# A change to a kernel

A Trainium2 kernel in raw Bass. Each change is traced through the code before it is run; then its result is given, and at the end why.

## The inputs

The reference program's inputs, by name, type and shape:

~~~text
x: float32 [4, 1024, 256]
ctx_1024: float32 [4, 77, 256]
mask_Bx1xSxS2_if1: int32 [4, 1, 1024, 77]
L0_attn_Wq: float32 [256, 256]
L0_attn_Wk: float32 [256, 256]
L0_attn_Wv: float32 [256, 256]
L0_attn_Wf1: float32 [256, 16]
L0_attn_Wf2: float32 [16, 256]
L0_attn_Wg: float32 [256, 16]
L0_attn_Wo1: float32 [256, 16]
L0_attn_Wo2: float32 [16, 256]
L0_attn_ln_w: float32 [256]
L0_attn_Wout: float32 [256, 256]
L0_xattn_Wq: float32 [256, 256]
L0_xattn_Wk: float32 [256, 256]
L0_xattn_Wv: float32 [256, 256]
L0_xattn_Wo: float32 [256, 256]
L0_xattn_bo: float32 [256]
L0_ffn_centroids: float32 [8, 256]
L0_ffn_routing_bias: float32 [8]
L0_ffn_Wfc_r: float32 [8, 1024, 256]
L0_ffn_Wproj_r: float32 [8, 256, 1024]
L0_ffn_Wfc_sh: float32 [2, 1024, 256]
L0_ffn_Wproj_sh: float32 [2, 256, 1024]
~~~

## The kernel

This version passes the check below. Parts that the changes do not touch are left out, as marked.

~~~python
from contextlib import ExitStack
import concourse.bass as bass
from concourse import mybir
F32 = mybir.dt.float32
I32 = mybir.dt.int32
ALU = mybir.AluOpType
ACT = mybir.ActivationFunctionType
AX = mybir.AxisListType
B, N, D = 4, 1024, 256
H, HD = 16, 16
SK = 77
NSH, NR, F = 2, 8, 1024
NE = NSH + NR
P = 128
KC = D // P
FG = F // P
W = B * P
TILES = N // P
QH = 4
HV, HC = 8, 4
CH = 2
NV = 2 * CH
NCH = 32
SB = CH * NCH
NSB = N // SB
R = P // SB
Q = P // NCH
O_FIRST = (3 * N - N) // 3
KEEP = O_FIRST // SB
FIRST_BOUND = O_FIRST // P
RING = 4
EH = HD + NV
QK = 2
MAX_PASSES = W // P
LN_EPS = 1e-5
NORM_EPS = 1e-12
# ... lines 37 to 43 stand in the diff
LAY_KEPT = LAY + 2 * CH
KC_SLOTS = W_COL, K_COL, V_COL, E_COL, XK_COL = range(5)
EXPERTS = range(NE)
LATE = NE - 5
STEP = 8
ROUTE = 25
def decoder_layer(nc, x, xT, ctxT, mask, wkv, wqr, wf1, wf2, wg, wo1, wo2, ln_w, wout,
                  cqT, ckT, cvT, coT, cbo, centT, rbias, wfcT, wpT, out):
    with ExitStack() as ctx:
        def sb(name, shape, dt=F32):
            return ctx.enter_context(nc.sbuf_tensor(name, shape, dt))
        def sem(name):
# ... lines 56 to 68 stand in the diff
        low_rank = sb("low_rank", [4 * HD + 1, D])
        w_f2, w_o2, c_bo = low_rank[0:HD], low_rank[2 * HD:3 * HD], low_rank[4 * HD:4 * HD + 1]
# ... lines 71 to 98 left out
        o_rows = sb("o_rows", [P, B, D])
        rt = sb("rt", [P, B, 2 * NR])
# ... lines 101 to 113 stand in the diff
        fc = sb("fc", [P, 2, KC, F])
# ... lines 115 to 125 stand in the diff
        xf1T = sb("xf1T", [HD, P])
        graw = sb("graw", [P, H])
# ... lines 128 to 144 left out
        SE = sb("SE", [P, RING, HV, EH])
        oprod = sb("oprod", [P, 2, CH, HV, EH])
# ... lines 147 to 171 stand in the diff
        LN_GATE, LN_1, LN_2, LN_3 = range(4)
        xT_v = xT.rearrange("b (c p) t -> p c b t", p=P)
# ... lines 174 to 193 left out
        def _(sp):
# ... lines 195 to 224 left out
            def period(p, m=None, f=None, load=None, bound=False, stored=None, ahead=R, stores=(None,) * R):
                def xt(j):
                    if j < ahead:
                        load_xt(p * R + (j + 2))
                def used(tile, i):
                    if tile is not None:
                        next_expert(tile, i)
                def outputs(j):
                    if stores[j] is not None:
                        store_o(stores[j])
                xt(0)
                used(f, LATE)
                if load is not None:
                    next_tile(load)
                used(f, LATE + 1)
                if not bound:
                    xt(1)
                used(f, LATE + 2)
                outputs(0)
                used(f, LATE + 3)
                used(f, LATE + 4)
                used(m, 0)
                if bound:
                    xt(1)
                used(m, 1)
                used(m, 2)
                if f is not None:
                    store_tile(f)
                used(m, 3)
                if bound:
                    if stored is not None:
                        store_tile(stored)
                    for e in EXPERTS[4:8]:
                        used(m, e)
                outputs(1)
                if not bound:
                    used(m, 4)
                elif m < TILES - 1:
                    used(m, 8)
                    used(m, 9)
# ... lines 265 to 272 left out
            sp.dma_start(hT[:, 2].rearrange("p (c n) -> p c n", c=KC), chunked(ckT)).then_inc(ctx_in, 16)
            sp.dma_start(hT[:, 3].rearrange("p (c n) -> p c n", c=KC), chunked(cvT)).then_inc(ctx_in, 16)
            load_xt(1)
            load_tile(0)
            for dst, src in ((c_q[:, :, :], cqT), (c_o[:, :, :], coT), (cent[:, :, 0], centT), (cent[:, :, 1], centT), (w_o1[:, :, :], wo1), (w_out[:, :, :], wout)):
                sp.dma_start(dst, chunked(src)).then_inc(xattn_w_in, 16)
            sp.dma_start(w_o2, wo2).then_inc(xattn_w_in, 16)
            sp.dma_start(c_bo, row(cbo)).then_inc(xattn_w_in, 16)
            sp.dma_start(r_bias[:, 1], row(rbias)).then_inc(xattn_w_in, 16)
# ... lines 282 to 289 stand in the diff
            period(6, 5, load=6, bound=True, stores=(12, 13))
            period(7, 6, load=7, bound=True, stored=5, ahead=0, stores=(14, 15))
            period(8, 7, bound=True, stored=6, ahead=0)
            store_tile(7)
            sp.wait_ge(out_stored, 16 * TILES + 1)
        @block.tensor
        def _(pe):
            mm = nc.tensor.matmul
# ... lines 298 to 352 left out
            def scores(m):
                for b in range(B):
                    for two in range(2):
                        if b:
                            pe.wait_ge(sc_sb, m * (2 * B) + (2 * b + two - 1))
                        for half in range(2):
                            for j in range(2):
                                rows = slice(QK * HD * (2 * two + j), QK * HD * (2 * two + j + 1))
# ... lines 361 to 370 left out
            def weigh_values(m, b):
                pe.wait_ge(eT_sb, m * (4 * B) + (4 * b + 4))
                for h in range(H):
                    rows = slice(h % 8 // 2 * 2 * HD, (h % 8 // 2 + 1) * 2 * HD)
# ... lines 375 to 403 left out
            def shared(m, e, between=lambda: None):
                par = e % 2
# ... lines 406 to 423 left out
                if e == 0:
                    pe.wait_ge(acc_sb, m * 2 + 1)
# ... lines 426 to 429 left out
                    ins = down(g)
                ins.then_inc(expert_used[par], 1)
# ... lines 432 to 476 stand in the diff
                    i = mm(ps[:, ACC + b // 2, (b % 2) * D:(b % 2 + 1) * D], twice[:, :], x2f[:, b], start=False, stop=b % 2 == 1)
                i.then_inc(acc_ps, 1)
# ... lines 479 to 488 stand in the diff
                    if q < preps:
                        prepare(p * R + (q // CH + 1), q % CH)
                def banks_read(q):
                    done = p * Q + (min(q, preps - 1) + CH + 1)
                    pe.wait_ge(kv_sb, min(done, NSB * CH) if isinstance(p, int) else done)
                def start():
                    if bound:
                        pe.wait_ge(gate_sb, m - FIRST_BOUND + 1)
# ... lines 497 to 524 left out
                if m is not None:
                    router(m)
                    shared(m, 0, lambda: places(m))
                    if bound and preps == Q:
                        pe.wait_ge(rt_sb, m + 1)
# ... lines 530 to 533 left out
                if upcoming is not None and not bound:
                    banks_read(3)
                    gate_rows(upcoming - FIRST_BOUND)
# ... lines 537 to 546 stand in the diff
                prepare(0, i)
            pe.wait_ge(ctx_in, 6 * 16)
            for half in range(KC):
# ... lines 550 to 552 left out
                i.then_inc(ctx_k_ps, 1)
            for b in range(B):
# ... lines 555 to 557 left out
                i.then_inc(ctx_v_ps, 1)
            pe.wait_ge(xattn_w_in, 10 * 16)
# ... lines 560 to 566 stand in the diff
            period(6, 5, bound=True, upcoming=6)
            period(7, 6, bound=True, preps=CH, upcoming=7)
            period(8, 7, bound=True, preps=0)
        @block.scalar
        def _(act):
            fn = nc.scalar.activation
# ... lines 573 to 616 left out
            def turn_weights(m, b):
                for q in range(H // QH):
                    act.wait_ge(eT_ps, m * (4 * B) + (4 * b + q + 1))
                    fn(eT[0:SK, q * QH:(q + 1) * QH].rearrange("k h g -> k (h g)"), ps[0:SK, TURNED[q], :], ACT.Copy
                       ).then_inc(eT_sb, 1)
            def weighed(m):
                for c in range(KC):
                    act.wait_ge(attT_ps, m * 2 + (c + 1))
                    fn(xtf[:, c], ps[:, WEIGHED[c], :], ACT.Copy).then_inc(attT_sb, 1)
            def router(m):
                out_of_banks(x2T, x2T_ps, x2T_sb, m)
# ... lines 628 to 639 stand in the diff
                    fn(hT[:, g % 4], ps[:, UP + g % 2, :], ACT.Gelu).then_inc(sh_gelu, 1)
                    if g == 3:
                        between()
# ... lines 643 to 701 stand in the diff
            def period(p, m=None, f=None, bound=False, preps=Q, upcoming=None):
                def prep(q):
                    if q < preps:
                        prepare(p * R + (q // CH + 1), q % CH)
                def start():
                    prep(0)
                    prep(1)
                    if bound:
                        project_rows(m - FIRST_BOUND)
                def attend():
                    if m is not None:
                        queries(m)
                        scores(m)
                def weigh():
                    if bound and upcoming is not None:
                        gate_rows(upcoming - FIRST_BOUND)
                    if m is not None:
                        exponentials(m, 0)
                        for b in range(B):
                            if b + 1 < B:
                                exponentials(m, b + 1)
                            turn_weights(m, b)
                        weighed(m)
                    if not bound:
                        prep(2)
                        prep(3)
                last_experts(f, (start, attend, weigh, lambda: None, lambda: None))
                if m is not None:
                    router(m)
                    shared(m, 0, lambda: weights(m))
                    if bound:
                        prep(2)
                        prep(3)
                    shared(m, 1)
                if upcoming is not None and not bound:
# ... lines 737 to 748 stand in the diff
            act.wait_ge(xattn_w_in, 10 * 16)
# ... lines 750 to 756 stand in the diff
            period(6, 5, bound=True, upcoming=6)
            period(7, 6, bound=True, preps=CH, upcoming=7)
            period(8, 7, bound=True, preps=0)
        @block.gpsimd
        def _(pool):
            tt = nc.gpsimd.tensor_tensor
            def rsqrt(kind, n):
                pool.wait_ge(ln_mv[kind], n * B + B)
# ... lines 765 to 770 stand in the diff
                kept = prep_of(sb_at) == PREP_KEPT
# ... lines 772 to 821 left out
            def prepare(sb_at, i, op):
# ... lines 823 to 829 stand in the diff
                    pool.wait_ge(step_done, base + (c * STEP + 4))
# ... lines 831 to 837 stand in the diff
                    tt(terms[:, :, :, NV], SE[:, (c - 1) % RING, :, 0:HD],
# ... lines 839 to 847 stand in the diff
                        for i, op in ops[n * len(ops) // left:(n + 1) * len(ops) // left]:
                            prepare(sb_at + 1, i, op)
            consts = 0
            def const(ins):
                nonlocal consts
                consts += 1
                ins.then_inc(pool_set, 1)
            def ordered():
                pool.wait_ge(pool_set, consts)
            memset, select = nc.gpsimd.memset, nc.gpsimd.affine_select
            for dst, value in ((ident[:, :], 0.0), (twice[:, :], 0.0), (before[:, :], 1.0), (ones[:, :], 1.0), (head_mask[:, :], 1.0),
# ... lines 859 to 865 stand in the diff
            const(select(out=ident[:, :], in_=ident[:, :], compare_op=ALU.not_equal, fill=1.0, base=0, pattern=[[-1, P]],
# ... lines 867 to 876 left out
            select(out=head_mask[:, :], in_=head_mask[:, :], compare_op=ALU.is_ge, fill=0.0, base=HD - 1, pattern=[[HD, 8]],
                   channel_multiplier=-1).then_inc(pool_const, 1)
# ... lines 879 to 898 stand in the diff
            red = nc.vector.tensor_reduce
            def due(t, first, count, at_once=1):
                return [i for i in range(count) if first + i // at_once == t]
            def layer_norm(t, at, kind, n, src, dst, ready=None):
                if t == at:
                    if ready is not None:
                        dve.wait_ge(*ready)
                    for b in range(B):
                        nc.vector.bn_stats(stats[:, b], src[:, b]).then_inc(ln_stats[kind], 1)
                    dve.wait_ge(ln_stats[kind], n * B + B)
                    dve.sem_inc(ln_seen[kind], 1)
                    for b in range(B):
                        nc.vector.bn_aggr(mv[:, b], stats[:, b]).then_inc(ln_mv[kind], 1)
                if t == at + 1:
                    dve.wait_ge(ln_rstd[kind], n * 2 + 2)
                    for b in range(B):
                        nc.vector.tensor_scalar(dst[:, b], src[:, b], mv[:, b, 0:1], rstd[:, b:b + 1], ALU.subtract, ALU.mult
                                                ).then_inc(ln_out[kind], 1)
# ... lines 917 to 934 left out
            def minima(t, m, at):
# ... lines 936 to 944 left out
            def shares(t, m, b, at):
# ... lines 946 to 952 left out
            def routing(m, part):
                raw_s, biased = rt[:, :, 0:NR], rt[:, :, NR:2 * NR]
                wide = lambda i: rone[:, i].unsqueeze(2).to_broadcast([P, B, NR])
                index = index8[:, :].unsqueeze(1).to_broadcast([P, B, NR])
                first_hot, second_hot = rbuf[:, 2], rbuf[:, 6]
                ts, copy = nc.vector.tensor_scalar, nc.vector.tensor_copy
                n = ROUTE_PARTS[part]
                def then(ins):
                    nonlocal n
                    n += 1
                    ins.then_inc(route, 1)
                def after():
                    dve.wait_ge(route, m * ROUTE + n)
# ... lines 966 to 988 left out
                if part == 4:
                    after()
                    tt(chosen[:, 0:B], first_hot, second_hot, ALU.add).then_inc(picked, 1)
                    then(tt(rbuf[:, 7], first_hot, second_hot, ALU.subtract))
                    after()
                    then(tt(rbuf[:, 7], rbuf[:, 7], raw_s, ALU.mult))
# ... lines 995 to 1026 stand in the diff
                if bound:
                    n = m - FIRST_BOUND
# ... lines 1029 to 1035 left out
                add_banks(t, at["resid"], x1[:, :, :], (wo_ps, m + 1), resid)
                layer_norm(t, at[LN_2], LN_2, m, x1[:, :, :], x2[:, :, :], (resid, m * 2 + 2))
# ... lines 1038 to 1045 stand in the diff
                    wide = src.unsqueeze(3).to_broadcast([P, src.shape[1], H, 2])
                    nc.vector.transpose(dst.rearrange("p n d -> p d n"), wide).then_inc(block_laid, 1)
                def by_d(src):
                    return src.rearrange("p (h d) -> p d h", h=H)
                dve.wait_ge(prep_pool, prep_before(sb_at + 1) if isinstance(sb_at, int) else sb_at * PREP + PREP)
                if later(sb_at):
                    dve.wait_ge(decayed, sb_at * NCH)
# ... lines 1053 to 1070 left out
            def steps(sb_at, keep, after=lambda t: None):
                base = sb_at * (NCH * STEP) + 2
# ... lines 1073 to 1112 left out
            def last_outputs(sb_at):
                n = sb_at - KEEP
                outputs(sb_at, NCH - 1)
                dve.wait_ge(o_sums, n * NCH + NCH)
                dve.wait_ge(o_stored, n * (CH * B * 16) + 1)
                for i in range(CH):
                    ins = nc.vector.transpose(otm[:, i].rearrange("p h a v -> p v (h a)"), osum[:, :, i].rearrange("p n v -> p v n"))
                ins.then_inc(o_ready, 1)
            def period(p, m=None, f=None, bound=False, keep=False):
                at = BOUND_AT if bound else FREE_AT
                def after(t):
# ... lines 1124 to 1129 stand in the diff
                    kept = keep and sb_at >= KEEP
                    steps(sb_at, kept, lambda t: after(j * SB + t))
                    if not isinstance(p, int) or sb_at + 1 < NSB:
                        lay_out(sb_at + 1)
                    if kept:
                        last_outputs(sb_at)
            for h in range(2):
                nc.vector.memset(SE[:, RING - 1, h * HC:(h + 1) * HC, 0:HD], 0.0).then_inc(step_done, 1)
# ... lines 1138 to 1143 left out
            for c in range(KC):
                dve.wait_ge(ctx_k_ps, c + 1)
                tt(keys[:, c], ps[:, UP + c, 0:B * SK].rearrange("p (b k) -> p b k", b=B).unsqueeze(2).to_broadcast([P, B, QK, SK]),
                   pair_mask[:, :].unsqueeze(1).unsqueeze(3).to_broadcast([P, B, QK, SK]), ALU.mult).then_inc(ctx_done, 1)
            for b in range(B):
                dve.wait_ge(ctx_v_ps, b // 2 * 2 + 2)
                for odd in range(2):
                    nc.vector.tensor_copy(
                        vals[:, b].rearrange("k (h o) d -> k o h d", o=2)[:, odd, :, odd * HD:(odd + 1) * HD],
                        ps[0:SK, ACC + b // 2, (b % 2) * D:(b % 2 + 1) * D].rearrange("k (h o d) -> k o h d", o=2, d=HD)[:, odd]
# ... lines 1154 to 1160 stand in the diff
            period(6, 5, bound=True, keep=True)
# ... lines 1162 to 1174 stand in the diff
           L0_ffn_Wproj_sh):
# ... lines 1176 to 1192 left out
    args = [nc.dram_tensor(k, a.shape, mybir.dt.from_np(a.dtype), kind="ExternalInput").ap() for k, a in arrays.items()]
    args.append(nc.dram_tensor("out_0", (TILES, P, B, D), F32, kind="ExternalOutput").ap())
    decoder_layer(nc, *args)
    r = run(nc, [arrays], core_ids=[0])
    rows = r.results[0]["out_0"].transpose(2, 0, 1, 3).reshape(B, N, D)
    return rows[:, np.argsort(order)]
~~~

## The check

Each version is built for the chip and then run in the instruction-level simulator with its race detector on. The run must end, and the outputs must be finite and agree with the reference within bounds. A version can fail by a data race, a semaphore race, a deadlock, NaN or inf, wrong values, a read of memory that it has not written, or a refusal by the build. The simulator fills memory that was never written with NaN and refuses most reads of bytes that still belong to an earlier tile. The race detector takes semaphore waits and drains, with what follows from them, as order. Queue order serves between TensorE's matmuls and transposes, except in the row-tile case below; on another engine it does not order a compute instruction's write after an earlier compute instruction's read, whatever the distance. It also counts as data races, when nothing orders them, two engines on one PSUM bank and 32-partition quadrant, reads included; two matmuls from different row tiles of one tiling mode into one bank and quadrant; and two Pool instructions in which different Q7 cores both read or both write the same 16 partitions, the cores being counted from each operand's start partition. A wait on an engine's compute instruction covers its earlier compute instructions. Most reads of SBUF or PSUM bytes last written under another tensor's name are refused, padding included.

## Change 1, to the kernel above

~~~diff
--- before.py
+++ after.py
@@ -37,7 +37,9 @@
 QSCALE = HD ** -0.5
 MASKED = 1e9 * QSCALE
 HUGE = 3e38
-FAR = 4096.0
+MAX_ALL = 2 * W // P + NR - 1
+REGION = MAX_ALL + 2
+MOVES = 2 * B
 PREP, PREP_KEPT = 42, 58
 PREP_FROM = 5
 LAY = CH + 2 * NV + 1
@@ -56,13 +58,12 @@
             return ctx.enter_context(nc.semaphore(name))
         ident, twice = sb("ident", [P, P]), sb("twice", [P, P])
         before, ones = sb("before", [P, P]), sb("ones", [P, P])
-        slots = sb("slots", [P, W + P])
         head_mask = sb("head_mask", [P, 8])
         pair_mask = sb("pair_mask", [P, QK])
         neg_half, neg_one, ln_eps = sb("neg_half", [P, H]), sb("neg_one", [P, H]), sb("ln_eps", [P, B])
         index8 = sb("index8", [P, NR])
-        pass_at = sb("pass_at", [1, MAX_PASSES])
-        lower = sb("lower", [1, NR + 1, NR])
+        pass_at = sb("pass_at", [P, MAX_PASSES])
+        lower = sb("lower", [P, NR + 1, NR])
         w_kv = sb("w_kv", [P, KC, 2 * D])
         w_q = sb("w_q", [P, KC, D])
         w_f1 = sb("w_f1", [P, KC, HD])
@@ -101,13 +102,17 @@
         rbuf = sb("rbuf", [P, 8, B, NR])
         rone = sb("rone", [P, 8, B])
         chosen = sb("chosen", [P, B + 1, NR])
-        w_tok = sb("w_tok", [P, B, NR])
-        neg_slot = sb("neg_slot", [P, B, NR])
-        over = sb("over", [1, NR, MAX_PASSES])
-        passes = sb("passes", [1, NR])
-        lterm = sb("lterm", [1, NR + 1, NR])
-        first_pass = sb("first_pass", [1, NR + 1])
+        w_tok = sb("w_tok", [P, 2, 2, B])
+        place = sb("place", [P, 2, B, NR])
+        over = sb("over", [P, NR, MAX_PASSES])
+        passes = sb("passes", [P, NR])
+        lterm = sb("lterm", [P, NR + 1, NR])
+        first_pass = sb("first_pass", [P, NR + 1])
+        first_row = sb("first_row", [P, NR])
+        row_of = sb("row_of", [P, 2, B])
+        rows = sb("rows", [P, 2, 2, B], I32)
         pass_base = sb("pass_base", [1, 1])
+        edges = sb("edges", [1, NR + 1])
         bounds = sb("bounds", [1, NR + 1], I32)
         x2f = sb("x2f", [P, B, D])
         x2T = xtf
@@ -115,11 +120,10 @@
         pj = sb("pj", [P, 2, FG, D])
         hT = sb("hT", [P, FG // 2, W])
         hR = hT[:, 0:2].rearrange("p a (g n) -> p (a g) n", n=P)
-        sel = sb("sel", [P, 2, B, P])
-        sel_w = sb("sel_w", [P, B, P])
-        selT = sb("selT", [P, B, P])
+        xg_rows = sb("xg_rows", [P, D])
         xg = sb("xg", [P, KC, P])
-        y = xg[:, :, :].rearrange("p c n -> p (c n)")
+        y = sb("y", [P, D])
+        y_back = sb("y_back", [P, 2, B, D])
         y_out = sb("y_out", [P, B, D])
         tiny = sb("tiny", [1, 1])
         xtp = sb("xtp", [P, KC, B, SB])
@@ -147,25 +151,29 @@
         osum = sb("osum", [P, NCH, CH, HV])
         otm = sb("otm", [P, CH, H, 2, HV])
         ps = ctx.enter_context(nc.psum_tensor("ps", [P, 8, 512], F32))
+        in_rows = [nc.dram_tensor(f"in_rows{i}", (REGION * P, D), F32, kind="Internal").ap() for i in range(2)]
+        out_rows = [nc.dram_tensor(f"out_rows{i}", (REGION * P, D), F32, kind="Internal").ap() for i in range(2)]
         ACC, UP, GATHER, A0, A1, PRE = 0, 2, 4, 5, 6, 7
         TURNED = UP, UP + 1, A0, A1
         WEIGHED = GATHER, PRE
         (attn_w_in, xattn_w_in, ctx_in, xt_in, expert_in0, expert_in1, tile_in, mask_in, o_stored, out_stored,
          pool_set, pool_const, dve_const, ctx_k_ps, ctx_v_ps, ctx_done, prep_a_ps, prep_b_ps, xf1_sb, fq_sb,
-         kv_sb, sum_seen, prep_pool, block_laid, block_seen, v_placed, step_done, decayed, o_terms, o_sums, o_ready,
-         cap_half, cap_done, x1T_ps, x1T_sb, q_ps, q_sb, sc_ps, sc_sb, capped, min_done, exp_done, eT_ps, eT_sb,
-         rden_done, shares_done, attT_ps, attT_sb, wo_ps, resid, x2T_ps, x2f_sb, x2T_sb, rt_ps, rt_sb, route,
-         w_done, picked, pos_ps, bounds_done, bounds_seen_pe, bounds_seen_act, gx_ps, gx_sb, xo1_ps, xo1_sb, gate_ps,
-         gate_sb, gated, wout_scaled, gT_ps, gT_sb, wout_ps, x_plus, sh_ps, sh_gelu, expert_used0, expert_used1, acc_ps,
-         acc_sb, warm, far_first, far_next, sel_first, sel_next, selw_done, gather_ps, xg_sb, up_ps, gelu_done, selT_ps, selT_sb, y_ps, y_sb) = map(sem, """
-            attn_w_in xattn_w_in ctx_in xt_in expert_in0 expert_in1 tile_in mask_in o_stored out_stored pool_set
-            pool_const dve_const ctx_k_ps ctx_v_ps ctx_done prep_a_ps prep_b_ps xf1_sb fq_sb kv_sb sum_seen
-            prep_pool block_laid block_seen v_placed step_done decayed o_terms o_sums o_ready cap_half cap_done x1T_ps
-            x1T_sb q_ps q_sb sc_ps sc_sb capped min_done exp_done eT_ps eT_sb rden_done shares_done attT_ps
-            attT_sb wo_ps resid x2T_ps x2f_sb x2T_sb rt_ps rt_sb route w_done picked pos_ps bounds_done bounds_seen_pe
-            bounds_seen_act gx_ps gx_sb xo1_ps xo1_sb gate_ps gate_sb gated wout_scaled gT_ps gT_sb wout_ps x_plus sh_ps
-            sh_gelu expert_used0 expert_used1 acc_ps acc_sb warm far_first far_next sel_first sel_next selw_done gather_ps xg_sb up_ps
-            gelu_done selT_ps selT_sb y_ps y_sb""".split())
+         kv_sb, sum_seen, prep_pool, block_laid, v_placed, step_done, decayed, o_terms, o_sums, o_ready,
+         cap_half, cap_done, x1T_ps, x1T_sb, q_ps, q_sb, sc_ps, sc_sb, capped, min_done, exp_done, eT_ps,
+         eT_sb, rden_done, shares_done, attT_ps, attT_sb, wo_ps, resid, x2T_ps, x2f_sb, x2T_sb, rt_ps, rt_sb,
+         route, w_done, picked, pos_ps, bounds_done, bounds_seen_pe, bounds_seen_act, gx_ps, gx_sb, xo1_ps,
+         xo1_sb, gate_ps, gate_sb, gated, wout_scaled, gT_ps, gT_sb, wout_ps, x_plus, sh_ps, sh_gelu,
+         expert_used0, expert_used1, acc_ps, acc_sb, warm, rows_done, scattered, xg_in, turn_ps, xg_sb, up_ps,
+         gelu_done, y_ps, y_sb, y_stored, y_complete, gathered, combined, rows_zeroed) = map(sem, """
+            attn_w_in xattn_w_in ctx_in xt_in expert_in0 expert_in1 tile_in mask_in o_stored out_stored
+            pool_set pool_const dve_const ctx_k_ps ctx_v_ps ctx_done prep_a_ps prep_b_ps xf1_sb fq_sb kv_sb
+            sum_seen prep_pool block_laid v_placed step_done decayed o_terms o_sums o_ready cap_half
+            cap_done x1T_ps x1T_sb q_ps q_sb sc_ps sc_sb capped min_done exp_done eT_ps eT_sb rden_done
+            shares_done attT_ps attT_sb wo_ps resid x2T_ps x2f_sb x2T_sb rt_ps rt_sb route w_done picked
+            pos_ps bounds_done bounds_seen_pe bounds_seen_act gx_ps gx_sb xo1_ps xo1_sb gate_ps gate_sb
+            gated wout_scaled gT_ps gT_sb wout_ps x_plus sh_ps sh_gelu expert_used0 expert_used1 acc_ps
+            acc_sb warm rows_done scattered xg_in turn_ps xg_sb up_ps gelu_done y_ps y_sb y_stored
+            y_complete gathered combined rows_zeroed""".split())
         expert_in, expert_used = (expert_in0, expert_in1), (expert_used0, expert_used1)
         ln_stats, ln_seen, ln_mv, ln_rstd, ln_out = ([sem(f"{what}{kind}") for kind in range(4)] for what in
                                                      ("stats", "stats_seen", "mv", "rstd", "norm"))
@@ -282,8 +290,12 @@
             sp.dma_start(lnw[:, :], ln_w.rearrange("(c p) -> p c", p=P), allow_slow_non_contiguous=True).then_inc(xattn_w_in, 16)
             load_expert(0)
             load_expert(1)
+            sp.wait_ge(pool_const, 1)
+            for i in range(2):
+                sp.dma_start(in_rows[i].rearrange("(p r) d -> p r d", p=P), o_rows[:, 0:1].to_broadcast([P, REGION, D])
+                             ).then_inc(rows_zeroed, 16)
             period(0, 0, load=1)
-            with sp.Fori(1, FIRST_BOUND - 1) as p:
+            for p in range(1, FIRST_BOUND - 1):
                 period(p, p, p - 1, load=p + 1)
             period(4, 4, 3, load=5)
             period(5, None, 4, stores=(10, 11))
@@ -432,45 +444,41 @@
             def load_bounds(m, experts):
                 pe.wait_ge(bounds_done, m + 1)
                 pe.sem_inc(bounds_seen_pe, 1)
-                edges = [pe.value_load(bounds[0:1, e - NSH:e - NSH + 1], min_val=0, max_val=TILES * NR * MAX_PASSES)
+                edges = [pe.value_load(bounds[0:1, e - NSH:e - NSH + 1], min_val=0, max_val=TILES * MAX_ALL)
                          for e in (*experts, experts[-1] + 1)]
                 return dict(zip(experts, zip(edges, edges[1:])))
+            def turn_rows():
+                for c in range(KC):
+                    i = nc.tensor.transpose(ps[:, UP, c * P:(c + 1) * P], xg_rows[:, c * P:(c + 1) * P], ident[:, :])
+                i.then_inc(turn_ps, 1)
+            def first_rows(m, lo):
+                pe.wait_ge(xg_in, (lo + (2 * m + 1)) * 16)
+                turn_rows()
             def routed(m, e, lo, hi):
                 par = e % 2
                 pe.wait_ge(expert_in[par], m * (16 * NE) + 32 * (e // 2 + 1))
-                pe.wait_ge(sel_first, m * NR + (e - NSH + 1))
                 with pe.If(lo < hi), pe.Fori(lo, hi) as n:
-                    pe.wait_ge(sel_next, n + 1)
-                    for c in range(KC):
-                        for b in range(B):
-                            i = mm(ps[:, GATHER, c * P:(c + 1) * P], x2f[:, b, c * P:(c + 1) * P], sel[:, par, b],
-                                   start=b == 0, stop=b == B - 1)
-                    i.then_inc(gather_ps, 1)
-                    pe.wait_ge(selw_done, n * B + B)
-                    for b in range(B):
-                        i = nc.tensor.transpose(ps[:, PRE, b * P:(b + 1) * P], sel_w[:, b], ident[:, :])
-                    i.then_inc(selT_ps, 1)
-                    pe.wait_ge(xg_sb, n + 1)
+                    pe.wait_ge(xg_sb, n + (m + 1))
                     for g in range(FG):
+                        if g == FG // 2:
+                            pe.wait_ge(y_sb, n + 1)
                         for c in range(KC):
                             i = mm(ps[:, UP + g // 4, g % 4 * P:(g % 4 + 1) * P], fc[:, par, c, g * P:(g + 1) * P], xg[:, c],
                                    start=c == 0, stop=c == KC - 1)
                         if g % 4 == 3:
                             i.then_inc(up_ps, 1)
-                    for c in range(KC):
-                        for g in range(FG):
-                            if c == 0 and g % 4 == 0:
-                                pe.wait_ge(gelu_done, n * 2 + (g // 4 + 1))
-                            i = mm(ps[:, UP + c, 0:P], hR[:, g], pj[:, par, g, c * P:(c + 1) * P],
-                                   start=g == 0, stop=g == FG - 1)
-                        i.then_inc(y_ps, 1)
-                    pe.wait_ge(selT_sb, n + 1)
-                    for c in range(KC):
-                        pe.wait_ge(y_sb, n * KC + (c + 1))
-                        for b in range(B):
-                            at = (b % 2) * D + c * P
-                            mm(ps[:, ACC + b // 2, at:at + P], selT[:, b], y[:, c * P:(c + 1) * P], start=False, stop=False)
+                    pe.wait_ge(gelu_done, n * 2 + 1)
+                    pe.wait_ge(xg_in, (n + (2 * m + 2)) * 16)
+                    turn_rows()
+                    pe.wait_ge(gelu_done, n * 2 + 2)
+                    for g in range(FG):
+                        i = mm(ps[:, UP + 1, 0:D], hR[:, g], pj[:, par, g], start=g == 0, stop=g == FG - 1)
+                    i.then_inc(y_ps, 1)
+                pe.wait_ge(y_ps, hi + 1)
                 pe.sem_inc(expert_used[par], 1)
+            def drained(m, hi):
+                pe.wait_ge(xg_sb, hi + (m + 1))
+                pe.wait_ge(y_sb, hi + 1)
             def residual(m):
                 pe.wait_ge(x2f_sb, m + 1)
                 for b in range(B):
@@ -479,10 +487,13 @@
             def last_experts(f, between):
                 bounds_of = load_bounds(f, EXPERTS[LATE:]) if f is not None else {}
                 for e, part in zip(EXPERTS[LATE:], between):
+                    if f is not None and e > LATE:
+                        drained(f, bounds_of[e][0])
                     part()
                     if f is not None:
                         routed(f, e, *bounds_of[e])
                 if f is not None:
+                    drained(f, bounds_of[NE - 1][1])
                     residual(f)
             def period(p, m=None, f=None, bound=False, preps=Q, upcoming=None):
                 def prep(q):
@@ -537,10 +548,13 @@
                 if m is not None:
                     own = EXPERTS[NSH:] if bound else EXPERTS[NSH:LATE]
                     bounds_of = load_bounds(m, own)
+                    first_rows(m, bounds_of[NSH][0])
                     for e in own:
                         routed(m, e, *bounds_of[e])
                 if bound:
+                    drained(m, bounds_of[NE - 1][1])
                     residual(m)
+            pe.sem_inc(y_ps, 1)
             pe.wait_ge(pool_const, 1)
             pe.wait_ge(attn_w_in, 5 * 16)
             for i in range(CH):
@@ -560,7 +574,7 @@
             pe.wait_ge(ctx_done, KC + 2 * B)
             period(0, 0)
             pe.wait_ge(wout_scaled, KC)
-            with pe.Fori(1, FIRST_BOUND - 1) as p:
+            for p in range(1, FIRST_BOUND - 1):
                 period(p, p, p - 1)
             period(4, 4, 3)
             period(5, None, 4, upcoming=5)
@@ -628,12 +642,14 @@
                 act.wait_ge(rt_ps, m + 1)
                 fn(rt[:, :, :].rearrange("g b e -> g (b e)"), ps[:, A0, 0:B * 2 * NR], ACT.Sigmoid).then_inc(rt_sb, 1)
                 act.wait_ge(ln_out[LN_2], m * B + B)
+                if m:
+                    act.wait_ge(scattered, m * (MOVES * 16))
                 fn(x2f[:, :, :].rearrange("g b d -> g (b d)"), x2[:, :, :].rearrange("g b d -> g (b d)"), ACT.Copy
                    ).then_inc(x2f_sb, 1)
             def weights(m):
                 act.wait_ge(route, m * ROUTE + 14)
-                fn(rone[:, 5], rone[:, 4], ACT.Sigmoid).then_inc(w_done, 1)
-                fn(rone[:, 6], rone[:, 4], ACT.Sigmoid, scale=-1.0).then_inc(w_done, 1)
+                fn(w_tok[:, m % 2, 0], rone[:, 4], ACT.Sigmoid).then_inc(w_done, 1)
+                fn(w_tok[:, m % 2, 1], rone[:, 4], ACT.Sigmoid, scale=-1.0).then_inc(w_done, 1)
             def shared(m, e, between=lambda: None):
                 for g in range(FG):
                     act.wait_ge(sh_ps, m * (2 * FG) + (e * FG + g + 1))
@@ -643,59 +659,54 @@
             def load_bounds(m, experts):
                 act.wait_ge(bounds_done, m + 1)
                 act.sem_inc(bounds_seen_act, 1)
-                edges = [act.value_load(bounds[0:1, e - NSH:e - NSH + 1], min_val=0, max_val=TILES * NR * MAX_PASSES)
-                         for e in (*experts, experts[-1] + 1)]
-                return dict(zip(experts, zip(edges, edges[1:])))
-            def select(e, at, far, far_count, done):
-                for b in range(B):
-                    fn(sel[:, e % 2, b], slots[:, at], ACT.Abs, bias=neg_slot[:, b, e - NSH:e - NSH + 1]).then_inc(far, 1)
-                act.wait_ge(far, far_count)
-                fn(sel[:, e % 2], sel[:, e % 2], ACT.Relu, scale=-1.0, bias=1.0).then_inc(done, 1)
-            def select_first(m, e, n):
-                count = m * NR + (e - NSH)
-                act.wait_ge(sel_first, count)
-                act.wait_ge(sel_next, n + 1)
-                select(e, slice(0, P), far_first, count * B + B, sel_first)
+                edges = [act.value_load(bounds[0:1, e - NSH:e - NSH + 1], min_val=0, max_val=TILES * MAX_ALL)
+                         for e in (NSH, *experts, experts[-1] + 1)]
+                return edges[0], dict(zip(experts, zip(edges[1:], edges[2:])))
+            def load_rows(m, at):
+                act.dma_start(xg_rows[:, :], in_rows[m % 2][bass.ds(at * P, P)]).then_inc(xg_in, 16)
+            def rows_turned(m, n):
+                act.wait_ge(turn_ps, n)
+                fn(xg[:, :, :].rearrange("p c n -> p (c n)"), ps[:, UP, 0:KC * P], ACT.Copy).then_inc(xg_sb, 1)
+            def first_rows(m, lo):
+                act.wait_ge(scattered, (m + 1) * (MOVES * 16))
+                act.dma_start(xg_rows[:, :], in_rows[m % 2][0:P]).then_inc(xg_in, 16)
+                rows_turned(m, lo + (m + 1))
+                act.dma_start(xg_rows[:, :], in_rows[m % 2][P:2 * P]).then_inc(xg_in, 16)
             def routed_experts(m, experts, before=()):
-                bounds_of = load_bounds(m, experts)
-                select_first(m, experts[0], bounds_of[experts[0]][0])
+                base, bounds_of = load_bounds(m, experts)
+                if experts[0] == NSH:
+                    first_rows(m, base)
                 for i, e in enumerate(experts):
-                    if e + 1 in experts:
-                        select_first(m, e + 1, bounds_of[e][0])
                     if i < len(before):
                         before[i]()
-                    routed(m, e, *bounds_of[e])
-            def routed(m, e, lo, hi):
-                r = e - NSH
-                act.wait_ge(sel_first, m * NR + (r + 1))
+                    routed(m, e, base, *bounds_of[e])
+                return bounds_of[experts[-1]][1]
+            def routed(m, e, base, lo, hi):
                 fn(tiny[:, :], tiny[:, :], ACT.Gelu).then_inc(warm, 1)
                 with act.If(lo < hi), act.Fori(lo, hi) as n:
-                    following = nc.s_assert_within(n + 1 - lo, 1, MAX_PASSES, skip_runtime_bounds_check_because=
-                                                   "a pass is counted for each 128 of the tile's 512 tokens at most")
-                    act.wait_ge(sel_next, n + 1)
-                    for b in range(B):
-                        fn(sel_w[:, b], sel[:, e % 2, b], ACT.Relu, scale=w_tok[:, b, r:r + 1]).then_inc(selw_done, 1)
-                    act.wait_ge(gather_ps, n + 1)
-                    fn(xg[:, :, :].rearrange("p c n -> p (c n)"), ps[:, GATHER, 0:KC * P], ACT.Copy).then_inc(xg_sb, 1)
-                    act.wait_ge(selT_ps, n + 1)
-                    fn(selT[:, :, :].rearrange("p b n -> p (b n)"), ps[:, PRE, :], ACT.Copy).then_inc(selT_sb, 1)
+                    at = nc.s_assert_within(n - base, 0, MAX_ALL - 1, skip_runtime_bounds_check_because=
+                                            "the tile's 1024 rows make no more passes than that")
                     for k in range(2):
                         act.wait_ge(up_ps, n * 2 + (k + 1))
                         fn(hT[:, k], ps[:, UP + k, :], ACT.Gelu
                            ).then_inc(gelu_done, 1)
-                    select(e, bass.ds(following * P, P), far_next, n * B + B, sel_next)
-                    for c in range(KC):
-                        act.wait_ge(y_ps, n * KC + (c + 1))
-                        fn(y[:, c * P:(c + 1) * P], ps[:, UP + c, 0:P], ACT.Copy).then_inc(y_sb, 1)
-            def sums(m):
+                    rows_turned(m, n + (m + 2))
+                    load_rows(m, at + 2)
+                    act.wait_ge(y_ps, n + 2)
+                    act.wait_ge(y_stored, n * 16 + 1)
+                    fn(y[:, :], ps[:, UP + 1, 0:D], ACT.Copy).then_inc(y_sb, 1)
+                    act.wait_ge(y_sb, n + 2)
+                    act.dma_start(out_rows[m % 2][bass.ds(at * P, P)], y[:, :]).then_inc(y_stored, 16)
+            def sums(m, hi):
                 act.wait_ge(acc_ps, m + 1)
                 act.wait_ge(out_stored, m * 16 + 1)
                 for a in range(2):
                     fn(halves(y_out[:, :, :])[:, a], ps[:, ACC + a, :], ACT.Copy).then_inc(acc_sb, 1)
+                act.wait_ge(y_stored, hi * 16 + 1)
+                act.sem_inc(y_complete, 1)
             def last_experts(f, between):
                 if f is not None:
-                    routed_experts(f, EXPERTS[LATE:], between)
-                    sums(f)
+                    sums(f, routed_experts(f, EXPERTS[LATE:], between))
                 else:
                     for part in between:
                         part()
@@ -737,12 +748,13 @@
                     gate_rows(upcoming - FIRST_BOUND)
                 if m is not None:
                     own = EXPERTS[NSH:] if bound else EXPERTS[NSH:LATE]
-                    routed_experts(m, own)
+                    hi = routed_experts(m, own)
                 if bound:
-                    sums(m)
+                    sums(m, hi)
             act.sem_inc(sh_gelu, 2)
             act.sem_inc(acc_sb, 1)
-            act.sem_inc(sel_next, 1)
+            act.sem_inc(y_sb, 1)
+            act.sem_inc(y_stored, 1)
             for i in range(CH):
                 prepare(0, i)
             act.wait_ge(pool_const, 1)
@@ -750,7 +762,7 @@
             for c in range(KC):
                 fn(w_out[:, c], w_out[:, c], ACT.Copy, scale=lnw[:, c:c + 1]).then_inc(wout_scaled, 1)
             period(0, 0)
-            with act.Fori(1, FIRST_BOUND - 1) as p:
+            for p in range(1, FIRST_BOUND - 1):
                 period(p, p, p - 1)
             period(4, 4, 3)
             period(5, None, 4, upcoming=5)
@@ -765,6 +777,23 @@
                 tt(rstd[:, :], mv[:, :, 1], ln_eps[:, 0:B], ALU.add).then_inc(ln_rstd[kind], 1)
                 pool.wait_ge(ln_rstd[kind], n * 2 + 1)
                 tt(rstd[:, :], rstd[:, :], neg_half[:, 0:B], ALU.pow).then_inc(ln_rstd[kind], 1)
+            def scatter(m, i):
+                k, b = divmod(i, B)
+                if i == 0:
+                    pool.wait_ge(rows_zeroed, 2 * 16)
+                    pool.wait_ge(rows_done, m + 1)
+                    pool.wait_ge(x2f_sb, m + 1)
+                nc.gpsimd.indirect_dma_start(in_rows[m % 2], bass.IndirectOffsetOnAxis(ap=rows[:, m % 2, k, b:b + 1], axis=0),
+                                             x2f[:, b], None).then_inc(scattered, 16)
+            def gather(m, i):
+                k, b = divmod(i, B)
+                if i == 0:
+                    pool.wait_ge(y_complete, m + 1)
+                    if m:
+                        pool.wait_ge(combined, m * MOVES)
+                nc.gpsimd.indirect_dma_start(y_back[:, k, b], None, out_rows[m % 2],
+                                             bass.IndirectOffsetOnAxis(ap=rows[:, m % 2, k, b:b + 1], axis=0)
+                                             ).then_inc(gathered, 16)
             heads = lambda a: a.rearrange("p c (h d) -> p c h d", h=H)
             by_head = lambda a: a.unsqueeze(3).to_broadcast([P, a.shape[1], H, HD])
             def preparations(sb_at):
@@ -823,7 +852,7 @@
                 if i:
                     pool.wait_ge(prep_pool, prep_before(sb_at) + i)
                 op().then_inc(prep_pool, 1)
-            def steps(sb_at, keep, following=True, norms=()):
+            def steps(sb_at, keep, following=True, jobs=()):
                 ops = list(enumerate(preparations(sb_at + 1))) if following else []
                 base = sb_at * (NCH * STEP) + 2
                 def output_terms(c):
@@ -831,7 +860,6 @@
                     tt(oprod[:, c % 2], SE[:, (c - 1) % RING].unsqueeze(1).to_broadcast([P, CH, HV, EH]),
                        rec_q[:, c].unsqueeze(2).to_broadcast([P, CH, HV, EH]), ALU.mult).then_inc(o_terms, 1)
                 pool.wait_ge(block_laid, laid_before(sb_at + 1))
-                pool.sem_inc(block_seen, 1)
                 for c in range(NCH):
                     at = base + c * STEP
                     pool.wait_ge(step_done, at + 2)
@@ -839,9 +867,9 @@
                        rec_g[:, c].unsqueeze(1).to_broadcast([P, HV, HD]), ALU.mult).then_inc(decayed, 1)
                     if keep:
                         output_terms(c)
-                    for t, kind, n in norms:
-                        if t // CH == c:
-                            rsqrt(kind, n)
+                    for at_t, job in jobs:
+                        if at_t // CH == c:
+                            job()
                     if c >= PREP_FROM:
                         pool.wait_ge(step_done, at + 6)
                         n, left = c - PREP_FROM, NCH - PREP_FROM
@@ -859,7 +887,7 @@
                                (lower[:, :, :], 1.0), (neg_half[:, :], -0.5), (neg_one[:, :], -1.0), (ln_eps[:, :], LN_EPS),
                                (o_rows[:, :, :], 0.0), (r_bias[:, 0], 0.0), (chosen[:, B], 0.0), (tiny[:, :], 0.0), (osum[:, :, :, :], 0.0), (coef[:, :, :, :], 0.0)):
                 const(memset(dst, value))
-            for dst, step, n, base in ((index8[:, :], 1, NR, -NR), (slots[:, :], 1, W + P, 0), (pass_at[:, :], P, MAX_PASSES, 0)):
+            for dst, step, n, base in ((index8[:, :], 1, NR, -NR), (pass_at[:, :], P, MAX_PASSES, 0)):
                 const(nc.gpsimd.iota(dst, pattern=[[step, n]], base=base, channel_multiplier=0,
                                      allow_small_or_imprecise_dtypes=True))
             ordered()
@@ -879,20 +907,39 @@
             pool.wait_ge(pool_set, consts)
             for i, op in enumerate(preparations(0)):
                 prepare(0, i, op)
-            def period(p, at, norms, keep=False):
+            def period(p, m=None, f=None, bound=False, keep=False):
+                at = BOUND_AT if bound else FREE_AT
+                jobs = []
+                if bound:
+                    jobs.append((at[LN_GATE] + 1, lambda: rsqrt(LN_GATE, m - FIRST_BOUND)))
+                if m is not None:
+                    jobs += [(at[LN_1] + 1, lambda: rsqrt(LN_1, m)), (at[LN_2] + 1, lambda: rsqrt(LN_2, m))]
+                    jobs += [(at["scatter"] + i * CH, lambda i=i: scatter(m, i)) for i in range(MOVES)]
+                if f is not None:
+                    jobs += [(at["gather"] + i * CH, lambda i=i: gather(f, i)) for i in range(MOVES)]
+                    jobs.append((at[LN_3] + 1, lambda: rsqrt(LN_3, f)))
                 for j in range(R):
                     sb_at = p * R + j
-                    steps(sb_at, keep and sb_at >= KEEP, not isinstance(p, int) or sb_at + 1 < NSB,
-                          [(at[kind] + 1 - j * SB, kind, n) for kind, n in norms if j == (at[kind] + 1) // SB])
-            period(0, FREE_AT, ((LN_1, 0), (LN_2, 0)))
-            with pool.Fori(1, FIRST_BOUND - 1) as p:
-                period(p, FREE_AT, ((LN_1, p), (LN_2, p), (LN_3, p - 1)))
-            period(4, FREE_AT, ((LN_1, 4), (LN_2, 4), (LN_3, 3)))
-            period(5, FREE_AT, ((LN_3, 4),), True)
-            period(6, BOUND_AT, ((LN_GATE, 0), (LN_1, 5), (LN_2, 5)), True)
-            period(7, BOUND_AT, ((LN_GATE, 1), (LN_1, 6), (LN_2, 6), (LN_3, 5)), True)
-            for kind, n in (LN_GATE, 2), (LN_1, 7), (LN_2, 7), (LN_3, 6), (LN_3, 7):
-                rsqrt(kind, n)
+                    steps(sb_at, keep and sb_at >= KEEP, sb_at + 1 < NSB,
+                          [(t - j * SB, job) for t, job in jobs if t // SB == j])
+            period(0, 0)
+            for p in range(1, FIRST_BOUND - 1):
+                period(p, p, p - 1)
+            period(4, 4, 3)
+            period(5, None, 4, keep=True)
+            period(6, 5, bound=True, keep=True)
+            period(7, 6, 5, bound=True, keep=True)
+            rsqrt(LN_GATE, 2)
+            rsqrt(LN_1, 7)
+            for i in range(MOVES):
+                gather(6, i)
+            rsqrt(LN_3, 6)
+            rsqrt(LN_2, 7)
+            for i in range(MOVES):
+                scatter(7, i)
+            for i in range(MOVES):
+                gather(7, i)
+            rsqrt(LN_3, 7)
         @block.vector
         def _(dve):
             tt = nc.vector.tensor_tensor
@@ -995,32 +1042,31 @@
                     after()
                     then(red(rone[:, 4], rbuf[:, 7], AX.X, ALU.add))
                 if part == 5:
-                    dve.wait_ge(picked, m + 1)
-                    then(ts(neg_slot[:, :, :], chosen[:, 0:B], FAR, -FAR, ALU.mult, ALU.add))
-                    after()
                     dve.wait_ge(pos_ps, m + 1)
-                    then(tt(neg_slot[:, :, :], neg_slot[:, :, :], ps[:, GATHER, 0:B * NR].rearrange("g (b e) -> g b e", b=B),
-                            ALU.subtract))
-                    total = ps[0:1, GATHER, B * NR:B * NR + NR].unsqueeze(2).to_broadcast([1, NR, MAX_PASSES])
-                    then(tt(over[:, :, :], total, pass_at[:, :].unsqueeze(1).to_broadcast([1, NR, MAX_PASSES]), ALU.is_gt))
+                    total = ps[:, GATHER, B * NR:B * NR + NR].unsqueeze(2).to_broadcast([P, NR, MAX_PASSES])
+                    then(tt(over[:, :, :], total, pass_at[:, :].unsqueeze(1).to_broadcast([P, NR, MAX_PASSES]), ALU.is_gt))
                     after()
                     then(red(passes[:, :], over[:, :, :], AX.X, ALU.add))
                     after()
-                    then(tt(lterm[:, :, :], lower[:, :, :], passes[:, :].unsqueeze(1).to_broadcast([1, NR + 1, NR]), ALU.mult))
+                    then(tt(lterm[:, :, :], lower[:, :, :], passes[:, :].unsqueeze(1).to_broadcast([P, NR + 1, NR]), ALU.mult))
                     after()
                     then(red(first_pass[:, :], lterm[:, :, :], AX.X, ALU.add))
                     after()
-                    then(tt(first_pass[:, :], first_pass[:, :], pass_base[:, :].to_broadcast([1, NR + 1]), ALU.add))
-                    after()
-                    then(copy(pass_base[:, :], first_pass[:, NR:NR + 1]))
+                    then(ts(first_row[:, :], first_pass[:, 0:NR], float(P), None, ALU.mult))
+                    then(tt(edges[:, :], first_pass[0:1, :], pass_base[:, :].to_broadcast([1, NR + 1]), ALU.add))
+                    after()
+                    then(tt(rbuf[:, 0], ps[:, GATHER, 0:B * NR].rearrange("g (b e) -> g b e", b=B),
+                            first_row[:, :].unsqueeze(1).to_broadcast([P, B, NR]), ALU.add))
+                    copy(bounds[:, :], edges[:, :]).then_inc(bounds_done, 1)
+                    then(copy(pass_base[:, :], edges[:, NR:NR + 1]))
                 if part == 6:
-                    dve.wait_ge(w_done, m * 2 + 2)
-                    then(tt(rbuf[:, 0], first_hot, wide(5), ALU.mult))
-                    then(tt(rbuf[:, 1], second_hot, wide(6), ALU.mult))
-                    after()
-                    then(tt(w_tok[:, :, :], rbuf[:, 0], rbuf[:, 1], ALU.add))
-                    after()
-                    copy(bounds[:, :], first_pass[:, :]).then_inc(bounds_done, 1)
+                    after()
+                    then(tt(place[:, 0], first_hot, rbuf[:, 0], ALU.mult))
+                    then(tt(place[:, 1], second_hot, rbuf[:, 0], ALU.mult))
+                    after()
+                    then(red(row_of[:, :, :], place[:, :, :, :], AX.X, ALU.add))
+                    after()
+                    copy(rows[:, m % 2], row_of[:, :, :]).then_inc(rows_done, 1)
                 assert n == ROUTE_PARTS[part + 1]
             def attention_after(t, m, bound, at):
                 caps(t, m)
@@ -1038,8 +1084,19 @@
                 for part, lag in enumerate(ROUTE_LAGS):
                     if t == at["routing"] + lag:
                         routing(m, part)
+            def combine(t, m, at):
+                if t == at:
+                    dve.wait_ge(acc_sb, m * 2 + 3)
+                    dve.wait_ge(w_done, m * 2 + 2)
+                    for k in range(2):
+                        dve.wait_ge(gathered, m * (MOVES * 16) + (k + 1) * (B * 16))
+                        for b in range(B):
+                            if k:
+                                dve.wait_ge(combined, m * MOVES + b + 1)
+                            nc.vector.scalar_tensor_tensor(y_out[:, b], y_back[:, k, b], w_tok[:, m % 2, k, b:b + 1], y_out[:, b],
+                                                           ALU.mult, ALU.add).then_inc(combined, 1)
             def last_norm(t, m, at):
-                layer_norm(t, at, LN_3, m, y_out[:, :, :], y_out[:, :, :], (acc_sb, m * 2 + 3))
+                layer_norm(t, at, LN_3, m, y_out[:, :, :], y_out[:, :, :], (combined, m * MOVES + MOVES))
             def lay_out(sb_at):
                 kept = isinstance(sb_at, int) and sb_at >= KEEP
                 def across(dst, src):
@@ -1124,6 +1181,7 @@
                     if m is not None:
                         attention_after(t, m, bound, at)
                     if f is not None:
+                        combine(t, f, at["combine"])
                         last_norm(t, f, at[LN_3])
                 for j in range(R):
                     sb_at = p * R + j
@@ -1154,7 +1212,7 @@
                     ).then_inc(ctx_done, 1)
             lay_out(0)
             period(0, 0)
-            with dve.Fori(1, FIRST_BOUND - 1) as p:
+            for p in range(1, FIRST_BOUND - 1):
                 period(p, p, p - 1)
             period(4, 4, 3)
             period(5, None, 4, keep=True)
@@ -1162,13 +1220,15 @@
             period(7, 6, 5, bound=True, keep=True)
             for t in range(P):
                 attention_after(t, 7, True, BOUND_AT)
+                combine(t, 6, BOUND_AT["combine"])
                 last_norm(t, 6, BOUND_AT[LN_3])
             for t in range(2):
+                combine(t, 7, 0)
                 last_norm(t, 7, 0)
 ROUTE_PARTS = 0, 1, 5, 7, 11, 14, 22, ROUTE
 ROUTE_LAGS = 0, 0, 1, 1, 2, 16, 17
-FREE_AT = {1: 1, "minima": 33, "shares": (42, 44, 46, 49), "resid": 73, 2: 73, "routing": 84, 3: 105}
-BOUND_AT = {"gated": 3, 0: 3, "x_plus": 9, 1: 9, "minima": 17, "shares": (24, 26, 28, 31), "resid": 41, 2: 41, "routing": 52, 3: 87}
+FREE_AT = {1: 1, "minima": 33, "shares": (42, 44, 46, 49), "resid": 73, 2: 73, "routing": 84, "gather": 86, "scatter": 104, "combine": 106, 3: 107}
+BOUND_AT = {"gated": 3, 0: 3, "x_plus": 9, 1: 9, "minima": 17, "shares": (24, 26, 28, 31), "resid": 41, 2: 41, "routing": 52, "gather": 14, "scatter": 72, "combine": 34, 3: 35}
 def kernel(x, ctx_1024, mask_Bx1xSxS2_if1, L0_attn_Wq, L0_attn_Wk, L0_attn_Wv, L0_attn_Wf1, L0_attn_Wf2, L0_attn_Wg,
            L0_attn_Wo1, L0_attn_Wo2, L0_attn_ln_w, L0_attn_Wout, L0_xattn_Wq, L0_xattn_Wk, L0_xattn_Wv, L0_xattn_Wo,
            L0_xattn_bo, L0_ffn_centroids, L0_ffn_routing_bias, L0_ffn_Wfc_r, L0_ffn_Wproj_r, L0_ffn_Wfc_sh,
~~~

### Trace

1. The diff, hunk by hunk.
- Constants: `MAX_ALL` = 8 + 8 − 1 = 15, `REGION` = 17, `MOVES` = 8; `FAR` goes.
- SBUF: `slots`, `sel`, `sel_w`, `selT`, `neg_slot` go. `pass_at`, `lower`, `over`, `passes`, `lterm`, `first_pass` grow to P partitions. New: `place`, `first_row`, `row_of`, `rows` (I32), `edges`, `xg_rows`, `y`, `y_back`.
- DRAM: `in_rows[2]`, `out_rows[2]`, 2176 × 256 each. New semaphores `rows_done`, `scattered`, `xg_in`, `turn_ps`, `y_stored`, `y_complete`, `gathered`, `combined`, `rows_zeroed`; `block_seen` goes.
- SP: zeroes `in_rows` from `o_rows[:, 0:1]`. The `Fori(1, FIRST_BOUND - 1)` loops become Python loops on all engines.
- PE: `turn_rows` (bank UP), `routed` (banks UP, UP+1), `drained`, `first_rows`; `y_ps` preset to 1.
- ACT: `scattered` wait in `router`; `weights` writes `w_tok`; `load_rows`, `rows_turned`, `y` store, `y_complete`; `y_sb` and `y_stored` preset to 1.
- Pool: `scatter`, `gather`, a jobs list.
- DVE: routing parts 5 and 6, `combine`, new `FREE_AT` and `BOUND_AT`.

2. Route counts. Part 5 has eight `then` calls (over, passes, lterm, first_pass, first_row, edges, rbuf, pass_base): 14 → 22. Part 6 has three: 22 → 25. Both match `ROUTE_PARTS`. `copy(bounds, edges)` follows the `after()` that covers `edges`. The `tt` on `edges` has both SBUF inputs at partition 0. Each `tt` takes at most one PSUM input. The select that shapes `lower` is left out.

3. Row indices. A token's row is its position within the expert plus 128 × first_pass. At most 15 passes occur, so scatter rows stay below 1920. `load_rows(m, at + 2)` with at ≤ 14 ends at row 17 × 128 = 2176, exactly the tensor's end. `gather` reads only rows of real passes, each stored by the `y` DMA.

4. `xg_in`, `turn_ps`, `xg_sb`, tile 0, lo = 0.
- ACT loads block 0 (`xg_in` 16). PE waits (0+1)·16 and turns (`turn_ps` 1).
- ACT waits `turn_ps` ≥ 1, copies (`xg_sb` 1), loads block 1 (32).
- Pass n=0: PE waits `xg_sb` ≥ 1, later `xg_in` ≥ 32, turns (2). ACT waits n+m+2 = 2, copies, loads block 2 (48).
- A tile with c passes issues c+2 loads and c+1 turns. Tile 1 starts with (c+2)·16 counted and waits for (c+3)·16, which matches `(lo + (2 * m + 1)) * 16`.

5. The last load of a tile is never turned. Take c = 8 for tile 0.
- Pass n=7 issues `load_rows(0, 9)` into `xg_rows`, the tenth load, bringing `xg_in` to 160.
- PE's last wait on `xg_in` in tile 0 is (7+2)·16 = 144, so no printed line waits for 160.
- Tile 1's `first_rows` then issues `act.dma_start(xg_rows[:, :], in_rows[1][0:P])` after only `act.wait_ge(scattered, 256)`.
- Does `scattered` imply the tenth load landed? It follows Pool's waits on `rows_zeroed`, `rows_done` and `x2f_sb`. Those follow DVE, ACT and PE work whose only link to `xg_in` is PE's wait at 144.
- ACT never waits on `xg_in`, and its `y_stored` wait counts other DMAs.
- The Trainium skill, "DMA: Bandwidth & Descriptors", states that two DMAs on one queue are not ordered by that queue; only the completion semaphore orders them.
- So loads ten and eleven write the same `xg_rows` bytes unordered. PE's wait for 176 needs both in full, since load twelve is issued only after that turn. The value 176 is therefore unambiguous, and the fault is one of data. It arises in period 1, at `first_rows(1)`.

6. Banks UP and UP+1 inside a pass.
- `turn_rows` into UP follows `gelu_done` ≥ 2n+1, which covers the Gelu read of UP.
- Down matmuls into UP+1 follow `gelu_done` ≥ 2n+2.
- The next pass writes UP after `xg_sb` ≥ n+m+1, and UP+1 at g = 4 after `y_sb` ≥ n+1 (preset 1, so the previous `y` copy).
- ACT overwrites `xg` after `turn_ps`; that transpose completes after the up matmuls in PE order.
- Between the experts of `last_experts` `drained` covers both copies. `hT[:, k]` is rewritten after `up_ps`, which follows the earlier down matmuls.
- At period start `part()` for e = LATE runs without `drained`; the banks `start` uses are left out.

7. `y` and `y_stored`. The copy for pass n waits `y_stored` ≥ 16n+1, the previous store in full. The store waits `y_sb` ≥ n+2. One store is in flight at a time. `sums` waits hi·16+1 before `y_complete`, which orders `gather`. The preset 1 is issued on ACT before any store.

8. `x2f`. `router(m)` waits `scattered` ≥ 128m, all of tile m−1's scatters. Tile m's scatters need `x2f_sb` ≥ m+1, so none of them can fill that count. Ordered.

9. `o_rows[:, 0:1]` is read by the zeroing DMAs after `pool_const` ≥ 1, whose select follows `ordered()` over the memsets. Later writes to `o_rows` on SP sit in left-out lines.

10. `gather` and `combine`.
- For i == 0 `gather` waits `y_complete` and `combined`; then eight DMAs each add 16 to `gathered`, with no wait between i = 3 and i = 4.
- `combine` for k = 0 waits `gathered` ≥ m·128 + 64 and reads `y_back[:, 0, b]`.
- Is gather 4 held until the first four have landed? In period 1 gathers 0 to 7 go at t = 86, 88, …, 100, in chunks c = 11 to 18 of j = 1. DVE runs `combine` at t = 106.
- The Pool waits between them are on `step_done` and `prep_pool`, neither of which counts the gathers.
- With all eight in flight, 64 can be made of increments from gathers 4 to 7 while gather 0 to 3 have partitions outstanding. The same DMA page warns of this: DMAs sharing a semaphore can fill each other's count.
- The wait for 64 can thus be met by different increments. The k = 1 wait, 128, is the full total and is sound.

11. Which comes first in period 1?
- `gather(0)` waits `y_complete` ≥ 1 from `sums(0)`, in period 1.
- Pool issues gather 4 at t = 94, and the first `scatter(1)` at t = 104. The eighth scatter goes at t = 118, chunk 27.
- `first_rows(1)` needs all eight scatters, so step 5's second load comes after t = 118.
- Pool reaches chunk 27 only after `step_done` for that chunk, which DVE posts after t = 106. DVE's `gathered` ≥ 64 wait is therefore passed first.

12. Deadlock. `scatter(0)` at t = 104 needs `rows_done` (DVE, t = 101) and `x2f_sb` (after LN_2, t = 74); both come earlier. In the tail the Pool order is LN_GATE, LN_1, gather 6, LN_3(6), LN_2(7), scatter 7, gather 7, LN_3(7). This matches DVE's t = 3, 9, 34, 35, 41, 69. No cycle shows in the printed lines. SBUF: `y_back` adds 8 KiB, `y` and `xg_rows` add 2 KiB, and about 10.5 KiB is removed, so there is no growth.

13. Weighing. Two faults hold on every schedule. The wait for `gathered` ≥ 64 amid eight unordered DMAs is reached at t = 106 of period 1. The unordered double write of `xg_rows` is reached after t = 118. The first could also surface as an unordered read of `y_back[:, 0]`, but its root is a count that different increments can meet. The forecast is a semaphore race on `gathered`, with a data race the next most likely report.

Verdict before the run: it fails with a semaphore race (chance of passing: 7 in 100).

### Result

The version failed with a semaphore race.

~~~text
SemaphoreRace: DVE (I-21399) waits for semaphore $191 gathered >= 64, which can be met by Pool (I-15585) (incremented it to 16), Pool (I-15593) (incremented it to 32), Pool (I-15603) (incremented it to 48), Pool (I-15613) (incremented it to 64) and also by Pool (I-15621) (incremented it to 80), Pool (I-15631) (incremented it to 96), Pool (I-15639) (incremented it to 112), Pool (I-15649) (incremented it to 128): on hardware the wait may pass after either.
~~~

## Trying a fix

Step 10 found it: DVE's first `gathered` >= 64 in `combine` is met by Pool's gathers 0 to 3 (16 to 64) or with help from 4 to 7 (80 to 128). Waiting once for the full 128 cures it; step 5's unawaited `xg_rows` load is mended too.

~~~diff
--- before.py
+++ after.py
@@ -703,4 +703,5 @@
                 for a in range(2):
                     fn(halves(y_out[:, :, :])[:, a], ps[:, ACC + a, :], ACT.Copy).then_inc(acc_sb, 1)
+                act.wait_ge(xg_in, (hi + (2 * m + 2)) * 16)
                 act.wait_ge(y_stored, hi * 16 + 1)
                 act.sem_inc(y_complete, 1)
@@ -1089,6 +1090,6 @@
                     dve.wait_ge(acc_sb, m * 2 + 3)
                     dve.wait_ge(w_done, m * 2 + 2)
+                    dve.wait_ge(gathered, (m + 1) * (MOVES * 16))
                     for k in range(2):
-                        dve.wait_ge(gathered, m * (MOVES * 16) + (k + 1) * (B * 16))
                         for b in range(B):
                             if k:
~~~

The next tile's gathers wait for `combined`, so only this tile's eight DMAs can meet the full total. Tiles 0 to m issue hi + 2(m + 1) loads, so the wait in `sums` covers the last one before another write of `xg_rows`, and needs nothing ACT has yet to issue. All gathers precede `combine`, so no cycle is added. The remaining risk is a hidden fault in the long new schedule or in left-out bank uses. Chance of passing: 70 in 100.

The patched version passed the check.

The run confirms the patch as a whole; it was not run on a chip. It cures the count on `gathered` and gives up letting the k = 0 sums start before gathers 4 to 7 land. The cause calls step 5's load "unawaited", but on a chip `act.wait_ge(y_stored, hi * 16 + 1)` already orders it, as the hindsight below shows, so there the `xg_in` wait adds an order that was not needed. Neither run shows whether the check needs it.

## Why change 1 failed

A wait for at least a count races when it can also be met by increments that are ordered neither after the wait nor after the increments that it counts. Gathers 4 to 7 are ordered after neither for the wait for 64. Before the change no such count existed: PE summed the routed experts in PSUM, and the last norm waited for `acc_sb` alone.

A chip could be harmed too (not run). The Trainium skill, "DMA: Bandwidth & Descriptors", states that each of the 16 engines adds 1 per software-generated DMA. Eight fast engines that post eight increments each reach the half count while other partitions of `y_back[:, 0]` are stale.

The trace in hindsight. The forecast was right. Step 10 decided it, and it holds.

Step 5 is false where it says that loads ten and eleven write "the same `xg_rows` bytes unordered". In `sums`, `act.wait_ge(y_stored, hi * 16 + 1)` stands ahead of the next `first_rows`. The last `y` store follows the last load on ACT's queue, and the DMA page says that a semaphore write lands after every earlier write from that engine; with 128 partitions on each side both DMAs use all 16 engines (not run on a chip). The full count of the store therefore covers the load. Of the "Two faults" in step 13 the second falls. The failing run reported only the first, and the patched version carries an added wait, so neither run tests step 5.

Steps 2, 6 and 9 left points to unprinted lines, and the patched version settles them for the simulator. Step 11's timing rested on DVE's unprinted `steps`; the order that it sought does not matter, since the second fault is none.

To carry over. When a change adds several DMAs that increment one semaphore with no wait between them, check that every wait on it asks for the full total of all that can be in flight. A wait for a part is not safe where it can also be met by increments that are ordered neither after that wait nor after the increments that it counts.
